# FFN work reordered around the recurrent step on the tensor, scalar and vector queues

A Trainium2 kernel in raw Bass, reviewed for correctness before it was run.

## The reference

~~~python
import numpy as np
import jax
import jax.numpy as jnp
def _softmax(x, axis=-1):
    return jax.nn.softmax(x, axis=axis)
def _gelu(x):
    return jax.nn.gelu(x, approximate=True)
def _silu(x):
    return jax.nn.silu(x)
def _sigmoid(x):
    return jax.nn.sigmoid(x)
def _layernorm(x, axis=-1, eps=1e-05):
    m = jnp.mean(x, axis=axis, keepdims=True)
    v = jnp.var(x, axis=axis, keepdims=True)
    return (x - m) / jnp.sqrt(v + eps)
def _scatter_add(tgt, idx, src, axis=0):
    return tgt.at[idx].add(src)
def _segment_sum(src, seg, n):
    return jax.ops.segment_sum(src, seg, n)
kernel_name = 'mk_adaln_ffn_d1_seqx_r8_eb8bde'
def setup_inputs(seed: int=0):
    np.random.seed(seed)
    _w = jnp.asarray
    def _rec_inputs():
        import jax
        import jax.numpy as jnp
        _rk = jax.random.key(seed)
        x = -1.394e-06 + 0.9999 * jax.random.normal(jax.random.fold_in(_rk, 1), (128, 32, 256), jnp.float32)
        _lenS = 32 - jax.random.randint(jax.random.fold_in(_rk, 7), (128,), 0, max(1, 32 // 4) + 1, jnp.int32)
        _lenS2 = 32 - jax.random.randint(jax.random.fold_in(_rk, 8), (128,), 0, max(1, 32 // 4) + 1, jnp.int32)
        cond_2048 = -0.00499425 + 1.0058 * jax.random.normal(jax.random.fold_in(_rk, 11), (128, 256), jnp.float32)
        return (x, cond_2048)
    x, cond_2048 = _rec_inputs()
    def _L0_cond_setup():
        import jax, jax.numpy as jnp
        import numpy as np
        B, T, D = (16, 128, 256)
        key = jax.random.key(seed)
        k0, k1, k2, k3 = jax.random.split(key, 4)
        scale = 1.0 / np.sqrt(D)
        return {'initial_state': jax.random.normal(k0, (B, D), jnp.float32), 'inputs': jax.random.normal(k1, (B, T, D), jnp.float32), 'W_ih': jax.random.normal(k2, (D, 3 * D), jnp.float32) * scale, 'W_hh': jax.random.normal(k3, (D, 3 * D), jnp.float32) * scale, 'b_ih': jnp.zeros((3 * D,), jnp.float32), 'b_hh': jnp.zeros((3 * D,), jnp.float32)}
    _L0_cond_all = _L0_cond_setup()
    _L0_cond_in = {k: v for k, v in _L0_cond_all.items() if k in ('W_ih', 'W_hh', 'b_ih', 'b_hh')}
    del _L0_cond_all
    def _L0_ffn_setup():
        import jax, jax.numpy as jnp
        import numpy as np
        GROUP_SIZE = 64
        def ternary_quant(w_fp32, g=GROUP_SIZE):
            w = w_fp32.astype(jnp.bfloat16)
            w_g = w.reshape(-1, g)
            scale = jnp.clip(jnp.mean(jnp.abs(w_g), axis=-1, keepdims=True), 1e-08, None)
            q = jnp.clip(jnp.round(w_g / scale), -1, 1)
            w_hat = (q * scale).reshape(w.shape)
            return w + jax.lax.stop_gradient(w_hat - w)
        def rms_norm(x):
            eps = jnp.finfo(x.dtype).eps.astype(jnp.float32)
            xf = x.astype(jnp.float32)
            inv = jax.lax.rsqrt(jnp.mean(xf * xf, axis=-1, keepdims=True) + eps)
            return (xf * inv).astype(x.dtype)
        key = jax.random.key(seed)
        k1, k2, k3 = jax.random.split(key, 3)
        B, S, D = (2, 256, 256)
        H = 4 * D
        x = jax.random.normal(k1, (B, S, D), dtype=jnp.float32).astype(jnp.bfloat16)
        w_gate_up = jax.random.normal(k2, (2 * H, D), dtype=jnp.float32) * 0.02
        w_proj = jax.random.normal(k3, (D, H), dtype=jnp.float32) * 0.02
        return {'x': x, 'w_gate_up': w_gate_up, 'w_proj': w_proj}
    _L0_ffn_all = _L0_ffn_setup()
    _L0_ffn_in = {k: v for k, v in _L0_ffn_all.items() if k in ('w_gate_up', 'w_proj')}
    del _L0_ffn_all
    return {'x': x, 'cond_2048': cond_2048, 'L0_cond_W_ih': _L0_cond_in['W_ih'], 'L0_cond_W_hh': _L0_cond_in['W_hh'], 'L0_cond_b_ih': _L0_cond_in['b_ih'], 'L0_cond_b_hh': _L0_cond_in['b_hh'], 'L0_ffn_w_gate_up': _L0_ffn_in['w_gate_up'], 'L0_ffn_w_proj': _L0_ffn_in['w_proj']}
def reference(x, cond_2048, L0_cond_W_ih, L0_cond_W_hh, L0_cond_b_ih, L0_cond_b_hh, L0_ffn_w_gate_up, L0_ffn_w_proj):
    import jax
    import jax.numpy as jnp
    def _L0_cond_ref(initial_state, inputs, W_ih, W_hh, b_ih, b_hh):
        import jax, jax.numpy as jnp
        import numpy as np
        B, T, D = (16, 128, 256)
        def cell(h, x):
            gi = x @ W_ih + b_ih
            gh = h @ W_hh + b_hh
            i_r, i_z, i_n = jnp.split(gi, 3, axis=-1)
            h_r, h_z, h_n = jnp.split(gh, 3, axis=-1)
            r = jax.nn.sigmoid(i_r + h_r)
            z = jax.nn.sigmoid(i_z + h_z)
            n = jnp.tanh(i_n + r * h_n)
            h_new = (1.0 - z) * n + z * h
            return (h_new, h_new)
        xs = jnp.swapaxes(inputs, 0, 1)
        _, hs = jax.lax.scan(cell, initial_state, xs)
        return jnp.swapaxes(hs, 0, 1)
    def _L0_ffn_ref(x, w_gate_up, w_proj):
        import jax, jax.numpy as jnp
        import numpy as np
        GROUP_SIZE = 64
        def ternary_quant(w_fp32, g=GROUP_SIZE):
            w = w_fp32.astype(jnp.bfloat16)
            w_g = w.reshape(-1, g)
            scale = jnp.clip(jnp.mean(jnp.abs(w_g), axis=-1, keepdims=True), 1e-08, None)
            q = jnp.clip(jnp.round(w_g / scale), -1, 1)
            w_hat = (q * scale).reshape(w.shape)
            return w + jax.lax.stop_gradient(w_hat - w)
        def rms_norm(x):
            eps = jnp.finfo(x.dtype).eps.astype(jnp.float32)
            xf = x.astype(jnp.float32)
            inv = jax.lax.rsqrt(jnp.mean(xf * xf, axis=-1, keepdims=True) + eps)
            return (xf * inv).astype(x.dtype)
        wq_gu = ternary_quant(w_gate_up)
        gu = jnp.einsum('bsd,hd->bsh', x, wq_gu)
        gate, up = jnp.split(gu, 2, axis=-1)
        h = jax.nn.silu(gate) * up
        hn = rms_norm(h)
        wq_p = ternary_quant(w_proj)
        return jnp.einsum('bsh,dh->bsd', hn, wq_p)
    x = x + _L0_ffn_ref(_L0_cond_ref(cond_2048, x, L0_cond_W_ih, L0_cond_W_hh, L0_cond_b_ih, L0_cond_b_hh), L0_ffn_w_gate_up, L0_ffn_w_proj)
    return x
_drawn_inputs = setup_inputs
def setup_inputs(seed=0):
    import zlib
    import numpy as np
    out = dict(_drawn_inputs(seed))
    spreads = {'L0_cond_b_ih': (0.0, 0.1), 'L0_cond_b_hh': (0.0, 0.1)}
    factors = {}
    for name, (base, spread) in spreads.items():
        noise = np.random.default_rng([zlib.crc32(name.encode()), seed]).standard_normal(out[name].shape)
        drawn = base * np.exp(spread * noise) if base else spread * noise
        out[name] = jnp.asarray(drawn.astype(out[name].dtype))
    for name, factor in factors.items():
        out[name] = (out[name] * factor).astype(out[name].dtype)
    return out
~~~

## The kernel before

This version passed the check below.

~~~python
from contextlib import ExitStack
import concourse.bass as bass
from concourse import mybir
ALU = mybir.AluOpType
ACT = mybir.ActivationFunctionType
F32 = mybir.dt.float32
F32R = mybir.dt.float32r
BF16 = mybir.dt.bfloat16
P = 128
KD = 2
GS = 4
QG = 64
EPS = 2.0 ** -23
RING = 4
PE_BEFORE = [["C6", "G0", "in", "C7", "S"], ["G2", "U2", "in", "D0"],
             ["G4", "U4", "in", "D2"], ["G6", "U6", "in", "G7", "U7"]]
PE_AFTER = [["U0", "n", "G1", "U1"], ["n", "G3", "U3", "D1"], ["n", "G5", "U5", "D3"], ["n", "D4", "D5"]]
PE_ALONE = ["G0", "C6", "U0", "C7", "S", "G1", "U1", "G2", "U2", "D0", "G3", "U3", "D1", "G4", "U4", "D2",
            "G5", "U5", "D3", "G6", "U6", "D4", "G7", "U7", "D5", "D6", "D7", "T"]
def f32(ap):
    return ap.bitcast(F32)
def gru_ffn(nc, x, x_t, cond, cond_t, w_ih, w_hh, b_ih, b_hh, w_gate_up_t, w_proj_t, out):
    B, T, D = x.shape
    H = w_proj_t.shape[0]
    HT = H // P
    NG = T // GS
    G3 = 3 * D
    assert B == P and D == KD * P and HT == 8 and w_gate_up_t.shape[1] == 2 * H and GS == 4
    with ExitStack() as ctx:
        def sb(name, shape, dt=F32):
            return ctx.enter_context(nc.sbuf_tensor(name, shape, dt))
        def psum(name, shape):
            return ctx.enter_context(nc.psum_tensor(name, shape, F32))
        def sem(name):
            return ctx.enter_context(nc.semaphore(name))
        ps_rz = psum("ps_rz", [P, 512])
        ps_n = psum("ps_n", [P, 512])
        ps_gate = psum("ps_gate", [P, 2, 512])
        ps_up = psum("ps_up", [P, 512])
        ps_out = psum("ps_out", [P, GS, D])
        ps_hT = psum("ps_hT", [P, KD, P])
        x_all = sb("x_all", [P, T, D])
        xT_all = sb("xT_all", [P, KD, T, P])
        cT = sb("cT", [P, KD, P])
        xT_hi = sb("xT_hi", [P, 2, KD, P], F32R)
        xT_lo = sb("xT_lo", [P, 2, KD, P], F32R)
        wi_hi = sb("wi_hi", [P, KD, G3], F32R)
        wi_lo = sb("wi_lo", [P, KD, G3], F32R)
        wh_hi = sb("wh_hi", [P, KD, G3], F32R)
        wh_lo = sb("wh_lo", [P, KD, G3], F32R)
        b_rz = sb("b_rz", [P, 2, 2 * D])
        bias = sb("bias", [P, 2, 512])
        zeros = sb("zeros", [P, 512], BF16)
        ident = sb("ident", [P, P])
        ones = sb("ones", [P, 1])
        table = sb("table", [P, 1])
        rz = sb("rz", [P, 2 * D])
        r_hn = sb("r_hn", [P, D])
        n_pre = sb("n_pre", [P, D])
        n_act = sb("n_act", [P, D])
        omz = sb("omz", [P, D])
        zh = sb("zh", [P, D])
        omz_n = sb("omz_n", [P, D])
        h_nat = sb("h_nat", [P, 2, D])
        new_hi = sb("new_hi", [P, KD, GS - 1, P], F32R)
        new_lo = sb("new_lo", [P, KD, GS - 1, P], F32R)
        grp_hi = sb("grp_hi", [P, KD, GS, P], F32R)
        grp_lo = sb("grp_lo", [P, KD, GS, P], F32R)
        wguT = sb("wguT", [P, KD, 2 * H], F32R)
        wpT = sb("wpT", [P, HT, D], F32R)
        q_abs = sb("q_abs", [P, 2, 512], BF16)
        q_sign = sb("q_sign", [P, 2, 512], BF16)
        q_mean = sb("q_mean", [P, 2, 512], BF16)
        q_scale = sb("q_scale", [P, 2, 512], BF16)
        q_keep = sb("q_keep", [P, 2, 512], BF16)
        q_sk = sb("q_sk", [P, 2, 512], BF16)
        q_ones = sb("q_ones", [P, P], BF16)
        work = sb("work", [P, 8, 512])
        sg, gsg, hid, hid_sq = (work[:, 2 * i:2 * i + 2, :] for i in range(4))
        hid_hi = sb("hid_hi", [P, RING, 512], F32R)
        hid_lo = sb("hid_lo", [P, RING, 512], F32R)
        sq_sum = sb("sq_sum", [P, 512])
        ms = sb("ms", [P, GS])
        inv = sb("inv", [P, GS])
        minus_half = sb("minus_half", [P, GS])
        o_st = sb("o_st", [P, GS, D])
        wi, wh = (work[:, 4 * i:4 * i + 3, :].rearrange("p j c -> p (j c)")
                  .rearrange("p (k n) -> p k n", k=KD) for i in range(2))
        raw = x_all[:].rearrange("p t d -> p (t d)")
        wgu = raw[:, 0:KD * 2 * H].rearrange("p (k n) -> p k n", k=KD)
        wpj = raw[:, KD * 2 * H:KD * 2 * H + HT * D].rearrange("p (j d) -> p j d", j=HT)
        q_diff, q_mag = (o_st[:, 2 * i:2 * i + 2, :].rearrange("p a c -> p (a c)").bitcast(BF16)
                         .rearrange("p (a c) -> p a c", a=2) for i in range(2))
        ld_x0, ld_x1, ld_xr, ld_x, ld_c, ld_cT, ld_wi, ld_wh, ld_b = (
            sem(n) for n in ("ld_x0", "ld_x1", "ld_xr", "ld_x", "ld_c", "ld_cT", "ld_wi", "ld_wh", "ld_b"))
        ld_w = [sem(f"ld_w{i}") for i in range(5)]
        zeroed, consts = sem("zeroed"), sem("consts")
        wi_hi_ok, wi_ok, wh_hi_ok, wh_ok = sem("wi_hi_ok"), sem("wi_ok"), sem("wh_hi_ok"), sem("wh_ok")
        bias_ok, opened = sem("bias_ok"), sem("opened")
        q_sum = sem("q_sum")
        q_abs_ok, q_sign_ok, q_mean_ok = sem("q_abs_ok"), sem("q_sign_ok"), sem("q_mean_ok")
        q_scale_ok, q_keep_ok, q_sk_ok, q_w_ok = (sem(n) for n in
                                                  ("q_scale_ok", "q_keep_ok", "q_sk_ok", "q_w_ok"))
        q_diff_ok, q_mag_ok = sem("q_diff_ok"), sem("q_mag_ok")
        rz_sum, n_sum, hT = sem("rz_sum"), sem("n_sum"), sem("hT")
        rz_ok, n_ok, h_hi, x_hi = (sem(n) for n in ("rz_ok", "n_ok", "h_hi", "x_hi"))
        rz_seed, n_seed = sem("rz_seed"), sem("n_seed")
        r_hn_ok, n_pre_ok, zh_ok, omz_n_ok, h_ok, h_lo, x_lo = (
            sem(n) for n in ("r_hn_ok", "n_pre_ok", "zh_ok", "omz_n_ok", "h_ok", "h_lo", "x_lo"))
        grp_hi_ok, grp_lo_ok = sem("grp_hi_ok"), sem("grp_lo_ok")
        gate, up = sem("gate"), sem("up")
        sg_ok, hid_hi_ok, hid_sq_ok = sem("sg_ok"), sem("hid_hi_ok"), sem("hid_sq_ok")
        gsg_ok, hid_ok, hid_lo_ok = sem("gsg_ok"), sem("hid_ok"), sem("hid_lo_ok")
        sq_added = sem("sq_added")
        down, sq_tok, ms_ok, inv_ok, o_ok, stored = (
            sem(n) for n in ("down", "sq_tok", "ms_ok", "inv_ok", "o_ok", "stored"))
        def up_bank(G, j):
            return ps_rz if isinstance(G, int) and G == NG - 1 and j % 2 else ps_up
        def state(hi_lo, s):
            new, grp = (new_hi, grp_hi) if hi_lo == "hi" else (new_lo, grp_lo)
            return new[:, :, s, :] if s < GS - 1 else grp[:, :, s, :]
        units = [("gu", k, r) for r in (0, HT) for k in range(KD)]
        units += [("gu", k, r) for r in (4, HT + 4) for k in range(KD)]
        units += [("pj", 0, j) for j in range(0, HT, 2)]
        NU = len(units)
        row_tiles = (0, HT, 4, HT + 4)
        prep_units = {0: [(2, 3), (4, 5), (6, 7), (8, 9)], 1: [(10, 11), (), (), ()]}
        FIRST_LATE = 10
        def q_sum_bank(u):
            i = 2 * (u % 2)
            return ps_out[:, i:i + 2, :].rearrange("p a d -> p (a d)")
        def unit_part(u, gate_up, proj):
            kind, k, r = units[u]
            if kind == "gu":
                return gate_up[:, k, r * P:(r + 4) * P]
            return proj[:, r:r + 2, :].rearrange("p j d -> p (j d)")
        block = ctx.enter_context(nc.Block())
        @block.sync
        def _(sp):
            gu = w_gate_up_t.rearrange("(k p) n -> p k n", p=P)
            xt = x_t.rearrange("(k p) t b -> p k t b", p=P)
            def load_gate_up(i):
                cols = slice(row_tiles[i] * P, (row_tiles[i] + 4) * P)
                sp.dma_start(wgu[:, :, cols], gu[:, :, cols]).then_inc(ld_w[i], 16)
            sp.dma_start(wi, w_ih.rearrange("(k p) n -> p k n", p=P)).then_inc(ld_wi, 16)
            sp.dma_start(xT_all[:, :, 0:2, :], xt[:, :, 0:2, :]).then_inc(ld_x0, 16)
            for i, b in enumerate((b_ih, b_hh)):
                row = b.rearrange("(o n) -> o n", o=1).to_broadcast([P, G3])
                sp.dma_start(b_rz[:, i, :], row[:, 0:2 * D]).then_inc(ld_b, 16)
                sp.dma_start(bias[:, 1, i * D:(i + 1) * D], row[:, 2 * D:G3]).then_inc(ld_b, 16)
            sp.dma_start(cT[:], cond_t.rearrange("(k p) b -> p k b", p=P)).then_inc(ld_cT, 16)
            sp.dma_start(wh, w_hh.rearrange("(k p) n -> p k n", p=P)).then_inc(ld_wh, 16)
            sp.dma_start(h_nat[:, 1, :], cond).then_inc(ld_c, 16)
            load_gate_up(0)
            sp.dma_start(xT_all[:, :, 2:2 * GS, :], xt[:, :, 2:2 * GS, :]).then_inc(ld_x1, 16)
            for i in range(1, 4):
                load_gate_up(i)
            sp.dma_start(wpj, w_proj_t.rearrange("(j p) d -> p j d", p=P)).then_inc(ld_w[4], 16)
            sp.dma_start(xT_all[:, :, 2 * GS:T, :], xt[:, :, 2 * GS:T, :]).then_inc(ld_xr, 16)
            sp.wait_ge(q_sign_ok, NU)
            sp.dma_start(x_all[:], x).then_inc(ld_x, 16)
            def store(G):
                sp.wait_ge(o_ok, G + 1)
                sp.dma_start(out[:, bass.ts(G, GS), :], o_st[:]).then_inc(stored, 16)
            with sp.Fori(0, NG) as G:
                store(G)
            sp.wait_ge(stored, 16 * NG)
        @block.gpsimd
        def _(pool):
            nc.gpsimd.memset(zeros[:], 0.0).then_inc(zeroed, 1)
            nc.gpsimd.memset(q_ones[:], 0.0).then_inc(zeroed, 1)
            nc.gpsimd.memset(ident[:], 0.0).then_inc(zeroed, 1)
            nc.gpsimd.memset(ones[:], 1.0).then_inc(consts, 1)
            nc.gpsimd.memset(minus_half[:], -0.5).then_inc(consts, 1)
            pool.wait_ge(zeroed, 3)
            nc.gpsimd.affine_select(out=ident[:], in_=ident[:], compare_op=ALU.not_equal, fill=1.0,
                                    base=0, pattern=[[-1, P]], channel_multiplier=1).then_inc(consts, 1)
            for h in range(P // QG):
                pool.wait_ge(consts, 3 + h)
                block_ones = q_ones[h * QG:(h + 1) * QG, h * QG:(h + 1) * QG]
                nc.gpsimd.memset(block_ones, 1.0).then_inc(consts, 1)
            pool.wait_ge(consts, 5)
            pool.wait_ge(ld_b, 64)
            nc.gpsimd.tensor_tensor(bias[:, 0, :], b_rz[:, 0, :], b_rz[:, 1, :],
                                    ALU.add).then_inc(bias_ok, 1)
            def straight_through(u):
                b = u % 2
                pool.wait_ge(q_scale_ok, u + 1)
                if u >= 2:
                    pool.wait_ge(q_w_ok, u - 1)
                nc.gpsimd.tensor_tensor(q_diff[:, b], q_scale[:, b], q_abs[:, b],
                                        ALU.subtract).then_inc(q_diff_ok, 1)
                pool.wait_ge(q_diff_ok, u + 1)
                nc.gpsimd.tensor_tensor(q_mag[:, b], q_abs[:, b], q_diff[:, b],
                                        ALU.add).then_inc(q_mag_ok, 1)
            for u in range(FIRST_LATE):
                straight_through(u)
            def tile(G, j):
                n = 8 * G + j
                pool.wait_ge(hid_hi_ok, n + 1)
                nc.gpsimd.tensor_tensor(hid_lo[:, j % RING], hid[:, j % 2], f32(hid_hi[:, j % RING]),
                                        ALU.subtract).then_inc(hid_lo_ok, 1)
                if j:
                    pool.wait_ge(hid_sq_ok, n + 1)
                    if j > 1:
                        pool.wait_ge(sq_added, 7 * G + j - 1)
                    nc.gpsimd.tensor_tensor(sq_sum[:], sq_sum[:], hid_sq[:, j % 2],
                                            ALU.add).then_inc(sq_added, 1)
            def finish(G):
                pool.wait_ge(ms_ok, G + 1)
                nc.gpsimd.tensor_tensor(inv[:], ms[:], minus_half[:], ALU.pow).then_inc(inv_ok, 1)
            def iteration(g, carry):
                if carry:
                    tile(g - 2, 7)
                    finish(g - 2)
                for j in range(HT - 1):
                    if isinstance(g, int) and g == 1 and j == 0:
                        straight_through(FIRST_LATE)
                    tile(g - 1, j)
                    if isinstance(g, int) and g == 1 and j == 0:
                        straight_through(FIRST_LATE + 1)
            iteration(1, False)
            with pool.Fori(2, NG) as g:
                iteration(g, True)
            iteration(NG, True)
            finish(NG - 1)
        @block.scalar
        def _(act):
            def rz_gates(t):
                act.wait_ge(rz_sum, t + 1)
                nc.scalar.activation(rz[:], ps_rz[:], ACT.Sigmoid).then_inc(rz_ok, 1)
            def seed_rz(t):
                if isinstance(t, int) and t == 0:
                    act.wait_ge(opened, 2)
                else:
                    act.wait_ge(rz_ok, t)
                nc.scalar.copy(ps_rz[:], bias[:, 0, :]).then_inc(rz_seed, 1)
            def seed_n(t):
                if not (isinstance(t, int) and t == 0):
                    act.wait_ge(n_pre_ok, t)
                nc.scalar.copy(ps_n[:], bias[:, 1, :]).then_inc(n_seed, 1)
            def n_gate(t):
                act.wait_ge(n_pre_ok, t + 1)
                nc.scalar.activation(n_act[:], n_pre[:], ACT.Tanh).then_inc(n_ok, 1)
            def state_hi(t, s):
                act.wait_ge(hT, t + 1)
                nc.scalar.copy(state("hi", s), ps_hT[:]).then_inc(h_hi, 1)
            def input_hi(t, b):
                nc.scalar.copy(xT_hi[:, b], xT_all[:, :, t, :]).then_inc(x_hi, 1)
            def silu_part(G, j):
                act.wait_ge(gate, 8 * G + j + 1)
                nc.scalar.activation(sg[:, j % 2], ps_gate[:, j % 2], ACT.Sigmoid).then_inc(sg_ok, 1)
            def hidden_parts(G, j):
                act.wait_ge(hid_ok, 8 * G + j + 1)
                nc.scalar.copy(hid_hi[:, j % RING], hid[:, j % 2]).then_inc(hid_hi_ok, 1)
                if j == 0:
                    if not (isinstance(G, int) and G == 0):
                        act.wait_ge(sq_tok, G)
                    nc.scalar.activation(sq_sum[:], hid[:, 0], ACT.Square).then_inc(hid_sq_ok, 1)
                    return
                if j >= 3:
                    act.wait_ge(sq_added, 7 * G + j - 2)
                elif not (isinstance(G, int) and G == 0):
                    act.wait_ge(sq_added, 7 * G)
                nc.scalar.activation(hid_sq[:, j % 2], hid[:, j % 2], ACT.Square).then_inc(hid_sq_ok, 1)
            def q_abs_of(u):
                b = u % 2
                kind, _, r = units[u]
                act.wait_ge(ld_w[row_tiles.index(r) if kind == "gu" else 4], 16)
                if u >= 2:
                    act.wait_ge(q_mag_ok, u - 1)
                    act.wait_ge(q_keep_ok, u - 1)
                nc.scalar.activation(q_abs[:, b], unit_part(u, wgu, wpj), ACT.Abs).then_inc(q_abs_ok, 1)
            def q_signs(u):
                b = u % 2
                if u >= 2:
                    act.wait_ge(q_sk_ok, u - 1)
                nc.scalar.activation(q_sign[:, b], unit_part(u, wgu, wpj), ACT.Sign).then_inc(q_sign_ok, 1)
            def q_means(u):
                b = u % 2
                act.wait_ge(q_sum, u + 1)
                if u >= 2:
                    act.wait_ge(q_scale_ok, u - 1)
                nc.scalar.activation(q_mean[:, b], q_sum_bank(u), ACT.Copy,
                                     scale=1.0 / QG).then_inc(q_mean_ok, 1)
            act.wait_ge(consts, 1)
            nc.scalar.activation(table[:], ones[:], ACT.Sigmoid)
            act.wait_ge(ld_wi, 16)
            for k in range(KD):
                nc.scalar.copy(wi_hi[:, k], wi[:, k]).then_inc(wi_hi_ok, 1)
            act.wait_ge(ld_x0, 16)
            input_hi(0, 0)
            act.wait_ge(bias_ok, 1)
            seed_rz(0)
            seed_n(0)
            act.wait_ge(ld_cT, 16)
            nc.scalar.copy(state("hi", GS - 1), cT[:]).then_inc(h_hi, 1)
            act.wait_ge(ld_wh, 16)
            for k in range(KD):
                nc.scalar.copy(wh_hi[:, k], wh[:, k]).then_inc(wh_hi_ok, 1)
            input_hi(1, 1)
            q_abs_of(0)
            q_abs_of(1)
            q_signs(0)
            q_signs(1)
            q_means(0)
            q_means(1)
            def iteration(g, ffn, carry):
                for s in range(GS):
                    t = GS * g + s
                    last = isinstance(g, int) and g == NG - 1
                    units_now = prep_units[g][s] if isinstance(g, int) and g in prep_units else ()
                    if ffn and s:
                        hidden_parts(g - 1, 2 * s - 1)
                    elif carry:
                        hidden_parts(g - 2, 7)
                    rz_gates(t)
                    if isinstance(g, int) and g == 0 and s == 0:
                        act.wait_ge(ld_x1, 16)
                    if isinstance(g, int) and g == 1 and s == 2:
                        act.wait_ge(ld_xr, 16)
                    if not (last and s == 3):
                        seed_rz(t + 1)
                    if not (last and s >= 2):
                        input_hi(t + 2, s % 2)
                    n_gate(t)
                    if not (last and s == 3):
                        seed_n(t + 1)
                    if not ffn:
                        for u in units_now:
                            q_abs_of(u)
                        for u in units_now:
                            q_signs(u)
                    elif units_now:
                        q_abs_of(units_now[0])
                        q_signs(units_now[0])
                    if ffn:
                        silu_part(g - 1, 2 * s)
                        if s == 3:
                            silu_part(g - 1, 7)
                    if ffn and units_now:
                        q_means(units_now[0])
                    state_hi(t, s)
                    if s == 3:
                        nc.scalar.copy(grp_hi[:, :, 0:3, :], f32(new_hi[:])).then_inc(grp_hi_ok, 1)
                    if not ffn:
                        for u in units_now:
                            q_means(u)
                    for u in units_now[1:] if ffn else ():
                        q_abs_of(u)
                        q_signs(u)
                        if u == units_now[1]:
                            hidden_parts(g - 1, 2 * s)
                        q_means(u)
                    if ffn:
                        if len(units_now) < 2:
                            hidden_parts(g - 1, 2 * s)
                        if s < 3:
                            silu_part(g - 1, 2 * s + 1)
            iteration(0, False, False)
            iteration(1, True, False)
            with act.Fori(2, NG - 1) as g:
                iteration(g, True, True)
            iteration(NG - 1, True, True)
            hidden_parts(NG - 2, 7)
            for j in range(HT):
                silu_part(NG - 1, j)
                if j:
                    hidden_parts(NG - 1, j - 1)
            hidden_parts(NG - 1, HT - 1)
        @block.vector
        def _(dve):
            def candidate(t, s):
                dve.wait_ge(rz_ok, t + 1)
                nc.vector.tensor_scalar(omz[:], rz[:, D:2 * D], -1.0, 1.0, ALU.mult, ALU.add)
                nc.vector.tensor_tensor(zh[:], rz[:, D:2 * D], h_nat[:, (s + 1) % 2, :],
                                        ALU.mult).then_inc(zh_ok, 1)
                dve.wait_ge(n_sum, t + 1)
                nc.vector.tensor_tensor(r_hn[:], rz[:, 0:D], ps_n[:, D:2 * D], ALU.mult).then_inc(r_hn_ok, 1)
                dve.wait_ge(r_hn_ok, t + 1)
                nc.vector.tensor_tensor(n_pre[:], r_hn[:], ps_n[:, 0:D], ALU.add).then_inc(n_pre_ok, 1)
            def new_state(t, s):
                dve.wait_ge(n_ok, t + 1)
                dve.wait_ge(zh_ok, t + 1)
                nc.vector.tensor_tensor(omz_n[:], omz[:], n_act[:], ALU.mult).then_inc(omz_n_ok, 1)
                dve.wait_ge(omz_n_ok, t + 1)
                nc.vector.tensor_tensor(h_nat[:, s % 2, :], omz_n[:], zh[:], ALU.add).then_inc(h_ok, 1)
            def state_lo(t, s):
                dve.wait_ge(h_hi, t + 2)
                nc.vector.tensor_tensor(state("lo", s), ps_hT[:], f32(state("hi", s)),
                                        ALU.subtract).then_inc(h_lo, 1)
            def input_lo(t, b):
                dve.wait_ge(x_hi, t + 1)
                nc.vector.tensor_tensor(xT_lo[:, b], xT_all[:, :, t, :], f32(xT_hi[:, b]),
                                        ALU.subtract).then_inc(x_lo, 1)
            def gated(G, j):
                dve.wait_ge(sg_ok, 8 * G + j + 1)
                nc.vector.tensor_tensor(gsg[:, j % 2], sg[:, j % 2], ps_gate[:, j % 2],
                                        ALU.mult).then_inc(gsg_ok, 1)
            def hidden(G, j):
                n = 8 * G + j
                dve.wait_ge(gsg_ok, n + 1)
                dve.wait_ge(up, n + 1)
                if not (isinstance(G, int) and n < 2):
                    dve.wait_ge(hid_sq_ok, n - 1)
                    dve.wait_ge(hid_lo_ok, n - 1)
                nc.vector.tensor_tensor(hid[:, j % 2], gsg[:, j % 2], up_bank(G, j)[:],
                                        ALU.mult).then_inc(hid_ok, 1)
            def mean_square(G):
                dve.wait_ge(sq_tok, G + 1)
                nc.vector.tensor_scalar(ms[:], ps_gate[:, 1, 0:GS], 1.0 / H, EPS, ALU.mult,
                                        ALU.add).then_inc(ms_ok, 1)
            def rows_out(G):
                dve.wait_ge(down, G + 1)
                dve.wait_ge(inv_ok, G + 1)
                if not (isinstance(G, int) and G == 0):
                    dve.wait_ge(stored, 16 * G)
                for s in range(GS):
                    last = nc.vector.scalar_tensor_tensor(
                        out=o_st[:, s, :], in0=ps_out[:, s, :], scalar=inv[:, s:s + 1],
                        in1=x_all[:, GS * G + s, :], op0=ALU.mult, op1=ALU.add)
                last.then_inc(o_ok, 1)
            def quantise(*us):
                for u in us:
                    dve.wait_ge(q_mean_ok, u + 1)
                    if u >= 2:
                        dve.wait_ge(q_diff_ok, u - 1)
                    nc.vector.tensor_scalar(q_scale[:, u % 2], q_mean[:, u % 2], 1e-8, None,
                                            ALU.max).then_inc(q_scale_ok, 1)
                for u in us:
                    dve.wait_ge(q_scale_ok, u + 1)
                    nc.vector.scalar_tensor_tensor(out=q_keep[:, u % 2], in0=q_scale[:, u % 2],
                                                   scalar=257.0 / 512.0, in1=q_abs[:, u % 2], op0=ALU.mult,
                                                   op1=ALU.is_lt).then_inc(q_keep_ok, 1)
                for u in us:
                    dve.wait_ge(q_keep_ok, u + 1)
                    dve.wait_ge(q_sign_ok, u + 1)
                    nc.vector.tensor_tensor(q_sk[:, u % 2], q_keep[:, u % 2], q_sign[:, u % 2],
                                            ALU.mult).then_inc(q_sk_ok, 1)
            def signed(u):
                b = u % 2
                dve.wait_ge(q_mag_ok, u + 1)
                dve.wait_ge(q_sk_ok, u + 1)
                nc.vector.tensor_tensor(unit_part(u, wguT, wpT), q_mag[:, b], q_sk[:, b], ALU.mult).then_inc(q_w_ok, 1)
            for k in range(KD):
                dve.wait_ge(wi_hi_ok, k + 1)
                nc.vector.tensor_tensor(wi_lo[:, k], wi[:, k], f32(wi_hi[:, k]), ALU.subtract).then_inc(wi_ok, 1)
            input_lo(0, 0)
            dve.wait_ge(h_hi, 1)
            nc.vector.tensor_tensor(state("lo", GS - 1), cT[:], f32(state("hi", GS - 1)),
                                    ALU.subtract).then_inc(h_lo, 1)
            for k in range(KD):
                dve.wait_ge(wh_hi_ok, k + 1)
                nc.vector.tensor_tensor(wh_lo[:, k], wh[:, k], f32(wh_hi[:, k]), ALU.subtract).then_inc(wh_ok, 1)
            input_lo(1, 1)
            dve.wait_ge(ld_c, 16)
            quantise(0)
            quantise(1)
            def iteration(g, ffn, carry):
                late = [0, 1] if isinstance(g, int) and g == 0 else []
                if isinstance(g, int) and g == 1:
                    late = list(prep_units[0][-1])
                for s in range(GS):
                    t = GS * g + s
                    last = isinstance(g, int) and g == NG - 1
                    units_now = prep_units[g][s] if isinstance(g, int) and g in prep_units else ()
                    if ffn and s:
                        gated(g - 1, 2 * s - 1)
                        hidden(g - 1, 2 * s - 1)
                    candidate(t, s)
                    if not (last and s >= 2):
                        input_lo(t + 2, s % 2)
                    new_state(t, s)
                    for u in late:
                        signed(u)
                    late = []
                    if ffn:
                        gated(g - 1, 2 * s)
                        if s:
                            hidden(g - 1, 2 * s)
                        if s == 3:
                            gated(g - 1, 7)
                            hidden(g - 1, 7)
                    if carry and s == 0:
                        mean_square(g - 2)
                    if ffn and units_now:
                        quantise(units_now[0])
                    state_lo(t, s)
                    if s == 3:
                        nc.vector.tensor_copy(grp_lo[:, :, 0:3, :], f32(new_lo[:])).then_inc(grp_lo_ok, 1)
                    if ffn and s == 0:
                        hidden(g - 1, 0)
                        for u in units_now[1:]:
                            signed(u - 1)
                            quantise(u)
                            late = [u]
                    else:
                        quantise(*units_now)
                        late = units_now
                    if carry and s == 0:
                        rows_out(g - 2)
            iteration(0, False, False)
            dve.wait_ge(ld_xr, 16)
            iteration(1, True, False)
            dve.wait_ge(ld_x, 16)
            with dve.Fori(2, NG - 1) as g:
                iteration(g, True, True)
            iteration(NG - 1, True, True)
            for j in range(HT):
                gated(NG - 1, j)
                hidden(NG - 1, j)
                if j == 0:
                    mean_square(NG - 2)
                if j == 1:
                    rows_out(NG - 2)
            dve.wait_ge(hid_hi_ok, HT * NG)
            dve.wait_ge(hid_lo_ok, HT * NG - 1)
            nc.vector.tensor_tensor(hid_lo[:, (HT - 1) % RING], hid[:, (HT - 1) % 2],
                                    f32(hid_hi[:, (HT - 1) % RING]), ALU.subtract).then_inc(hid_lo_ok, 1)
            dve.wait_ge(hid_sq_ok, HT * NG)
            dve.wait_ge(sq_added, (HT - 1) * NG - 1)
            nc.vector.tensor_tensor(sq_sum[:], sq_sum[:], hid_sq[:, (HT - 1) % 2], ALU.add).then_inc(sq_added, 1)
            mean_square(NG - 1)
            rows_out(NG - 1)
        @block.tensor
        def _(pe):
            def three_passes(dst, hi, lo, w_hi, w_lo, cols, stop):
                for k in range(KD):
                    pe.matmul(dst, hi[:, k, :], w_hi[:, k, cols], start=False, stop=False, skip_group_check=True)
                    pe.matmul(dst, hi[:, k, :], w_lo[:, k, cols], start=False, stop=False, skip_group_check=True)
                for k in range(KD):
                    mm = pe.matmul(dst, lo[:, k, :], w_hi[:, k, cols], start=False, stop=stop and k == KD - 1,
                                   skip_group_check=True)
                return mm
            def input_rz(t, b):
                pe.wait_ge(rz_seed, t + 1)
                pe.wait_ge(x_lo, t + 1)
                three_passes(ps_rz[:], xT_hi[:, b], xT_lo[:, b], wi_hi, wi_lo, slice(0, 512), False)
            def input_n(t, b):
                pe.wait_ge(n_seed, t + 1)
                three_passes(ps_n[:, 0:D], xT_hi[:, b], xT_lo[:, b], wi_hi, wi_lo, slice(512, G3), False)
            def state_product(t, s):
                hi, lo = state("hi", (s - 1) % GS), state("lo", (s - 1) % GS)
                pe.wait_ge(h_hi, t + 1)
                cols = slice(0, 512)
                for k in range(KD):
                    pe.matmul(ps_rz[:], hi[:, k, :], wh_hi[:, k, cols], start=False, stop=False, skip_group_check=True)
                    pe.matmul(ps_rz[:], hi[:, k, :], wh_lo[:, k, cols], start=False, stop=False, skip_group_check=True)
                pe.wait_ge(h_lo, t + 1)
                for k in range(KD):
                    mm = pe.matmul(ps_rz[:], lo[:, k, :], wh_hi[:, k, cols], start=False, stop=(k == KD - 1),
                                   skip_group_check=True)
                mm.then_inc(rz_sum, 1)
                three_passes(ps_n[:, D:2 * D], hi, lo, wh_hi, wh_lo, slice(512, G3), True).then_inc(n_sum, 1)
            def transpose_state(t, s):
                pe.wait_ge(h_ok, t + 1)
                for k in range(KD):
                    mm = pe.transpose(ps_hT[:, k, :], h_nat[:, s % 2, k * P:(k + 1) * P], ident[:])
                mm.then_inc(hT, 1)
            def hidden_product(bank, G, j, row_tile, signal):
                for k in range(KD):
                    w = wguT[:, k, row_tile * P:(row_tile + 1) * P]
                    for i, part in enumerate((grp_hi, grp_lo)):
                        mm = pe.matmul(bank, w, part[:, k].rearrange("p s b -> p (s b)"),
                                       start=(k == 0 and i == 0), stop=(k == KD - 1 and i == 1))
                mm.then_inc(signal, 1)
            def gate_product(G, j):
                n = 8 * G + j
                if isinstance(G, int) and G == 0 and j in (0, 4):
                    pe.wait_ge(q_w_ok, j + 4)
                if j == 1 and not (isinstance(G, int) and G == 0):
                    pe.wait_ge(ms_ok, G)
                if j == 0:
                    pe.wait_ge(grp_hi_ok, G + 1)
                    pe.wait_ge(grp_lo_ok, G + 1)
                if not (isinstance(G, int) and n < 2):
                    pe.wait_ge(gsg_ok, n - 1)
                hidden_product(ps_gate[:, j % 2], G, j, j, gate)
            def up_product(G, j):
                n = 8 * G + j
                alone = isinstance(G, int) and G == NG - 1
                if alone and j:
                    pe.wait_ge(hid_ok, n - 1)
                elif not (isinstance(G, int) and n < 1):
                    pe.wait_ge(hid_ok, n)
                hidden_product(up_bank(G, j)[:], G, j, HT + j, up)
            def down_product(G, j):
                if isinstance(G, int) and G == 0:
                    pe.wait_ge(q_w_ok, HT + j // 2 + 1)
                    pe.wait_ge(q_mean_ok, NU)
                elif j == 0:
                    pe.wait_ge(o_ok, G)
                for part, ok in ((hid_hi, hid_hi_ok), (hid_lo, hid_lo_ok)):
                    pe.wait_ge(ok, 8 * G + j + 1)
                    for s in range(GS):
                        mm = pe.matmul(ps_out[:, s, :], part[:, j % RING, s * P:(s + 1) * P], wpT[:, j, :],
                                       start=(j == 0 and s % 2 == 0 and part is hid_hi),
                                       stop=(j == HT - 1 and part is hid_lo), skip_group_check=True)
                if j == HT - 1:
                    mm.then_inc(down, 1)
            def token_squares(G):
                pe.wait_ge(sq_added, 7 * (G + 1))
                pe.wait_ge(gsg_ok, 8 * (G + 1))
                for s in range(GS):
                    mm = pe.matmul(ps_gate[:, 1, s:s + 1], sq_sum[:, s * P:(s + 1) * P], ones[:],
                                   start=True, stop=True)
                mm.then_inc(sq_tok, 1)
            def q_group_sums(u):
                b = u % 2
                pe.wait_ge(q_abs_ok, u + 1)
                if u >= 2:
                    pe.wait_ge(q_mean_ok, u - 1)
                pe.matmul(q_sum_bank(u), q_ones[:], q_abs[:, b],
                          start=True, stop=True).then_inc(q_sum, 1)
            def ffn_item(g, item):
                kind, j = item[0], int(item[1:] or 0)
                if kind == "G":
                    gate_product(g - 1, j)
                elif kind == "U":
                    up_product(g - 1, j)
                elif kind == "D":
                    down_product(g - 1, j)
                elif kind == "C":
                    down_product(g - 2, j)
                else:
                    token_squares(g - 2 if kind == "S" else g - 1)
            def iteration(g, ffn, carry):
                for s in range(GS):
                    t = GS * g + s
                    last = isinstance(g, int) and g == NG - 1
                    summed = list(prep_units[g][s]) if isinstance(g, int) and g in prep_units else []
                    state_product(t, s)
                    for item in PE_BEFORE[s]:
                        if item == "in":
                            if not (last and s == 3):
                                input_rz(t + 1, (s + 1) % 2)
                            if ffn and summed:
                                q_group_sums(summed.pop(0))
                        elif ffn and (carry or item[0] not in "CS"):
                            ffn_item(g, item)
                    transpose_state(t, s)
                    if not ffn:
                        for u in summed:
                            q_group_sums(u)
                    for item in PE_AFTER[s]:
                        if item == "n":
                            if not (last and s == 3):
                                input_n(t + 1, (s + 1) % 2)
                        elif ffn:
                            ffn_item(g, item)
                        if ffn and summed:
                            q_group_sums(summed.pop(0))
            pe.wait_ge(consts, 5)
            for bank in (ps_rz, ps_n):
                pe.matmul(bank[:], q_ones[:], zeros[:], start=True, stop=True).then_inc(opened, 1)
            pe.wait_ge(wi_ok, KD)
            input_rz(0, 0)
            input_n(0, 0)
            pe.wait_ge(wh_ok, KD)
            q_group_sums(0)
            q_group_sums(1)
            iteration(0, False, False)
            iteration(1, True, False)
            with pe.Fori(2, NG - 1) as g:
                iteration(g, True, True)
            iteration(NG - 1, True, True)
            pe.wait_ge(rz_ok, T)
            for item in PE_ALONE:
                ffn_item(NG, item)
_INS = [('x', (0, 1, 2)), ('x', (2, 1, 0)), ('cond_2048', (0, 1)), ('cond_2048', (1, 0)),
        ('L0_cond_W_ih', (0, 1)), ('L0_cond_W_hh', (0, 1)), ('L0_cond_b_ih', (0,)), ('L0_cond_b_hh', (0,)),
        ('L0_ffn_w_gate_up', (1, 0)), ('L0_ffn_w_proj', (1, 0))]
_OUTS = [((128, 32, 256), 'float32')]
def kernel(**inputs):
    import numpy as _np
    import concourse.bacc as _bacc
    from concourse import mybir as _mybir
    from concourse.bass_utils import run_bass_kernel_spmd as _run
    nc = _bacc.Bacc("TRN2", target_bir_lowering=False, num_devices=1)
    arrays, args = {}, []
    for i, (name, axes) in enumerate(_INS):
        a = _np.ascontiguousarray(_np.transpose(inputs[name], axes))
        arrays[f"in_{i}_{name}_dram"] = a
        args.append(nc.dram_tensor(f"in_{i}_{name}_dram", a.shape, _mybir.dt.from_np(a.dtype), kind="ExternalInput").ap())
    for i, (shape, dtype) in enumerate(_OUTS):
        dt = _mybir.dt.from_np(_np.dtype(dtype))
        args.append(nc.dram_tensor(f"out_{i}_dram", shape, dt, kind="ExternalOutput").ap())
    gru_ffn(nc, *args)
    r = _run(nc, [arrays], core_ids=[0])
    got = tuple(r.results[0][f"out_{i}_dram"] for i in range(len(_OUTS)))
    return got[0]
~~~

## The change

The change shortens the critical path of the GRU step by moving feed-forward work of the previous group out of its way. On the tensor engine the last up projection of a group now follows the state transpose and the next input's n product. On the scalar engine the odd hidden tiles 1, 3 and 5 are processed after the gates and the re-seeding of the PSUM banks. On the vector engine the last hidden product follows the low half of the state and the group copy, so the next step's operands are ready sooner.

~~~diff
--- before.py
+++ after.py
@@ -12,10 +12,10 @@
 QG = 64
 EPS = 2.0 ** -23
 RING = 4
 PE_BEFORE = [["C6", "G0", "in", "C7", "S"], ["G2", "U2", "in", "D0"],
-             ["G4", "U4", "in", "D2"], ["G6", "U6", "in", "G7", "U7"]]
-PE_AFTER = [["U0", "n", "G1", "U1"], ["n", "G3", "U3", "D1"], ["n", "G5", "U5", "D3"], ["n", "D4", "D5"]]
+             ["G4", "U4", "in", "D2"], ["G6", "U6", "in", "G7"]]
+PE_AFTER = [["U0", "n", "G1", "U1"], ["n", "G3", "U3", "D1"], ["n", "G5", "U5", "D3"], ["n", "U7", "D4", "D5"]]
 PE_ALONE = ["G0", "C6", "U0", "C7", "S", "G1", "U1", "G2", "U2", "D0", "G3", "U3", "D1", "G4", "U4", "D2",
             "G5", "U5", "D3", "G6", "U6", "D4", "G7", "U7", "D5", "D6", "D7", "T"]
 def f32(ap):
     return ap.bitcast(F32)
@@ -309,11 +309,9 @@
                 for s in range(GS):
                     t = GS * g + s
                     last = isinstance(g, int) and g == NG - 1
                     units_now = prep_units[g][s] if isinstance(g, int) and g in prep_units else ()
-                    if ffn and s:
-                        hidden_parts(g - 1, 2 * s - 1)
-                    elif carry:
+                    if carry and s == 0:
                         hidden_parts(g - 2, 7)
                     rz_gates(t)
                     if isinstance(g, int) and g == 0 and s == 0:
                         act.wait_ge(ld_x1, 16)
@@ -325,8 +323,10 @@
                         input_hi(t + 2, s % 2)
                     n_gate(t)
                     if not (last and s == 3):
                         seed_n(t + 1)
+                    if ffn and s:
+                        hidden_parts(g - 1, 2 * s - 1)
                     if not ffn:
                         for u in units_now:
                             q_abs_of(u)
                         for u in units_now:
@@ -479,16 +479,17 @@
                         if s:
                             hidden(g - 1, 2 * s)
                         if s == 3:
                             gated(g - 1, 7)
-                            hidden(g - 1, 7)
                     if carry and s == 0:
                         mean_square(g - 2)
                     if ffn and units_now:
                         quantise(units_now[0])
                     state_lo(t, s)
                     if s == 3:
                         nc.vector.tensor_copy(grp_lo[:, :, 0:3, :], f32(new_lo[:])).then_inc(grp_lo_ok, 1)
+                        if ffn:
+                            hidden(g - 1, 7)
                     if ffn and s == 0:
                         hidden(g - 1, 0)
                         for u in units_now[1:]:
                             signed(u - 1)
~~~

## The check

The check is the build for the chip, then a run in the instruction-level simulator with its race detector on. The run must end, and the outputs must be finite and agree with the reference within bounds. The ways it can end:

A. it passes
B. a data race: two accesses to the same memory (SBUF, PSUM or DRAM) that nothing orders, a PSUM bank conflict among them
C. a semaphore race: a wait that different increments can meet, or an increment or clear that is not ordered with a wait and can change what the wait sees
D. deadlock or hang: instructions wait on each other for ever, whether the build finds the cycle, the simulator stops, or the run times out
E. NaN or inf turns up in an output or on the way
F. wrong values: finite, but they differ from the reference by more than the check allows
G. a read of memory that was never written or still holds another tile's data, or an access out of bounds
H. the build refuses the kernel: no space, an operand or instruction that the hardware rules do not allow, or a check of the builder such as low-precision accumulation
I. the chip stops the program with an error

## The review, before the run

**Group state buffers, `grp_hi` and `grp_lo` (least trust).** In iteration g the items `G0..G7` and `U0..U7` are products for group g-1. Each reads all four slots through `part[:, k].rearrange("p s b -> p (s b)")`. The same buffers are single-copy and are refilled for group g at s = 3 of the same iteration:
- `state("hi", 3)` is `grp_hi[:, :, 3, :]`, written by ACT in `state_hi` after only `act.wait_ge(hT, t + 1)`.
- ACT then writes slots 0 to 2 with the `grp_hi[:, :, 0:3, :]` copy.
- DVE writes `grp_lo` slot 3 in `state_lo` after `dve.wait_ge(h_hi, t + 2)`, then slots 0 to 2.

None of these writes waits for a semaphore that says that the group's readers have finished. The only protection was PE order for `grp_hi`. `U7` stood before `transpose_state(t, 3)`, and PE matmuls complete in program order (the Trainium skill, "TensorE: Matmul & The Clock Gate"). So `hT` at t + 1 implied that every read of the old group was done.

Now s = 3 runs `G6, U6, in, G7`, the transpose, `n, U7, D4, D5`. `U7` is issued after the increment that releases the writers.

Take g = 1, the first iteration with FFN work, so t = 7. `hT` reaches 8, and ACT may write `grp_hi[:, :, 3, :]` with the state of step 7. PE meanwhile runs six matmuls of `input_n(8)` and then `up_product(0, 7)`, which should read the state of step 3 there.

A chain from `U7` to the writers does not exist. Before `state_hi`, ACT waits for hidden tile 5 and gates 6 and 7. Before `state_lo`, DVE runs `hidden(6)` and `gated(7)`. None of these needs `up` at 8. DVE's `hidden(0, 7)`, which does need it, was itself moved after the `grp_lo` copy.

The reverse chain is absent too: `U7` waits on `hid_ok`, and `input_n` on `n_seed`, never on `h_hi` or `grp_hi_ok`. Read and write are unordered, for both halves, in every iteration from 1 to NG-1. `G7` stays before the transpose and is safe. `PE_ALONE` is safe because no further state is written.

**`hid_hi`/`hid_lo` ring of 4.** Tile j reuses the slot of j-4, guarded by PE order of `D(j-4)` before `U(j)`. `U7` still follows `D3`; the next `U0` and `U1` follow `D4` and `D5`; `U2` and `U3` follow `C6` and `C7`. Safe.

**`hid`, `hid_sq`, `sq_sum`.** `hidden(7)` waits for `hid_sq_ok` and `hid_lo_ok` of tile 5; ACT now produces the first after `seed_n`, and GpSimd the second after ACT's `hid_hi_ok`. The `sq_added` thresholds still match 7 increments per group. `sq_sum` still waits on `sq_tok`. Safe.

**`gsg`, `sg`, `ps_gate`, `ps_up`.** `gated(7)` waits for `sg_ok`, which ACT raises there after its wait for `hid_ok` of tile 5, and the next `gated(1)` waits for one that ACT raises after its wait for `hid_ok` of tile 7, so `gsg` slot 1 is free each time. The next `U0` waits `hid_ok` at 8G, which covers `hidden(7)`. Safe.

**Deadlock.** `D1`, `D3` and `D5` need tiles 1, 3 and 5, which ACT runs straight after `seed_n`; the PE item `n` before them needs that same seed. `U7` needs `hidden(6)`, which DVE runs before `state_lo`. `state_hi` needs `silu` 7, whose `G7` is still before the transpose. Next iteration, `hidden_parts(g - 2, 7)` needs `hidden(7)`, already issued at the end of the previous one. No cycle found.

**Counts, operands, initialisation.** Each signal is still incremented once per tile or step, the loop bounds are unchanged, and no shape or dtype changes. Iteration 0 is untouched, and `grp` is fully written before group 0 is read.

**Numerics.** Without a race report, an up tile of hidden rows would mix two groups' states and the result would be finite but wrong.

Chances: A 2%, B 91%, C 1%, D 2%, E 0.5%, F 2%, G 0.5%, H 0.5%, I 0.5%.
Forecast: B

## The result

The version failed with a data race.

~~~text
RaceCondition: Single-core race (core 0)
READ(grp_hi) without proper synchronization with prior op WRITE(grp_hi) which is Activation instruction #115, but this READ is only synchronized with Activation instructions through #113.
Prior Instruction I-566 : ACT TensorCopy wait:S[hT]>=8 out=[dt.float32r@grp_hi_set+384:[[1024, 128], [512, 2], [1, 128]]] in=[dt.float32@ps_hT_set:[[256, 128], [1, 256]]]  update:S[h_hi]++1
Current Instruction I-2094 :  PE Matmult wait:S[hid_ok]>=7 out=[dt.float32@ps_up_set:[[512, 128], [1, 512]]] in=[dt.float32r@grp_hi_set:[[1024, 128], [1, 512]], dt.float32r@wguT_set+1920:[[4096, 128], [1, 128]]] start_tensor_calc=True stop_tensor_calc=False tile_size=(128, 128) tile_position=(0, 0) 
~~~

## The repair

A later version passed the same check. Against the failing version:

~~~diff
--- before.py
+++ after.py
@@ -13,8 +13,8 @@
 EPS = 2.0 ** -23
 RING = 4
 PE_BEFORE = [["C6", "G0", "in", "C7", "S"], ["G2", "U2", "in", "D0"],
-             ["G4", "U4", "in", "D2"], ["G6", "U6", "in", "G7"]]
-PE_AFTER = [["U0", "n", "G1", "U1"], ["n", "G3", "U3", "D1"], ["n", "G5", "U5", "D3"], ["n", "U7", "D4", "D5"]]
+             ["G4", "U4", "in", "D2"], ["G6", "U6", "in", "G7", "D4", "U7"]]
+PE_AFTER = [["U0", "n", "G1", "U1"], ["n", "G3", "U3", "D1"], ["n", "G5", "U5", "D3"], ["n", "D5"]]
 PE_ALONE = ["G0", "C6", "U0", "C7", "S", "G1", "U1", "G2", "U2", "D0", "G3", "U3", "D1", "G4", "U4", "D2",
             "G5", "U5", "D3", "G6", "U6", "D4", "G7", "U7", "D5", "D6", "D7", "T"]
 def f32(ap):
@@ -480,6 +480,7 @@
                             hidden(g - 1, 2 * s)
                         if s == 3:
                             gated(g - 1, 7)
+                            hidden(g - 1, 7)
                     if carry and s == 0:
                         mean_square(g - 2)
                     if ffn and units_now:
@@ -487,8 +488,6 @@
                     state_lo(t, s)
                     if s == 3:
                         nc.vector.tensor_copy(grp_lo[:, :, 0:3, :], f32(new_lo[:])).then_inc(grp_lo_ok, 1)
-                        if ffn:
-                            hidden(g - 1, 7)
                     if ffn and s == 0:
                         hidden(g - 1, 0)
                         for u in units_now[1:]:
~~~

## Which parts matter

Each of these was run through the same check:

- only the part of the repair at lines 16 to 17 (from `["G4", "U4", "in", "D2"], ["G6", "U6", "in", "G7"]]`) of the failing version: passed the check
- only the part of the repair at lines 483 to 483 (from `if carry and s == 0:`) of the failing version: failed with a data race, as before
- only the part of the repair at lines 490 to 491 (from `if ffn:`) of the failing version: failed with a data race, as before

## Why

The fault is the move of `"U7"` from `PE_BEFORE[3]` to `PE_AFTER[3]`. In iteration g, `U7` is `up_product(g - 1, 7)`. It reads all four slots of `grp_hi` and `grp_lo`, which hold group g-1 and exist in one copy. `transpose_state(t, 3)` stands between the two lists. Its `mm.then_inc(hT, 1)` is what lets ACT refill slot 3 for group g.

The tool names both sides:
- The reader has `wguT_set+1920`, and 1920 / 128 = 15 = HT + 7, so it is `U7`. The offset within `wguT` belongs to k = 0, and the other operand is `grp_hi`, so it is the first matmul of the product. Its wait `S[hid_ok]>=7` is `pe.wait_ge(hid_ok, n)` with n = 7, hence G = 0 and g = 1.
- The writer has `wait:S[hT]>=8`, so t = 7, the s = 3 step of g = 1. Its output `grp_hi_set+384` is 3 × 128, slot 3. This is `state_hi(7, 3)`.

Both hang off the same transpose. PE issues the transpose of step 7, then `input_n(8)`, then `U7`. ACT writes slot 3 once `hT` is 8. Nothing makes that write wait for `U7`, and nothing makes `U7` wait for that write.

The limit "through #113" fits the code. ACT's last instructions there are `silu_part(0, 6)`, `silu_part(0, 7)` and the state copy, with one wait each. If the copy is #115, then #113 is the activation for tile 6. `U7` reaches back to it because `hid_ok` at 7 comes from `hidden(0, 6)`, which follows `gated(0, 6)`. DVE runs `gated(0, 7)` only after `hidden(0, 6)`, so activation 7 and the copy lie outside that chain. That numbering is read off the code, not printed.

The repair that counts is at lines 16 to 17; alone it passed. It puts `"D4", "U7"` after `"G7"`, before the transpose. PE finishes matmuls in program order, so `hT` at t + 1 now says that every read of the old group is done. ACT waits for `hT`, and DVE's `grp_lo` write waits for `h_hi`, which follows. This restores the missing order and does not just quiet the checker.

The other two parts put `hidden(g - 1, 7)` back before `state_lo`. Each alone failed with the data race as before, and the passing run of lines 16 to 17 leaves that call late. So its place is not the cause.

Line 483 alone leaves two calls of `hidden(g - 1, 7)`, and lines 490 to 491 alone leave none in the iteration. Those runs show only that a data race remains. An early `hidden(g - 1, 7)` does make DVE wait for `up` before it writes `grp_lo`, but ACT's write of `grp_hi` is not held by it.

`U7` and `D4` moved in one part, so no run separates them. `D4` neither reads nor writes the group state, and the version before the change passed with `D4` after the transpose. Moving `U7` alone should therefore be enough (not run).

The report covers only slot 3 of `grp_hi` in g = 1. The races on slots 0 to 2, on `grp_lo` and in later iterations follow from the code and were not reported.

## On a chip

It could do harm: ACT and PE are separate instruction streams ordered only by semaphores (the Trainium skill, "Trainium Architecture — The Big Picture"), so ACT can overwrite slot 3 while PE is still in `input_n(8)` or streaming `U7`, and the up tile would then be computed partly or wholly from the wrong group's states, which nothing in the kernel checks. Whether the overlap happens in a given run depends on timing, and no chip run is shown.

## The review in hindsight

The review was right on the letter and on the place. The deciding step was asking what had protected the single-copy group buffers and finding, for `grp_hi`, no wait on the readers: "The only protection was PE order." From there it worked g = 1, t = 7, `hT` at 8 and `up_product(0, 7)`, the same pair of accesses that the tool printed.

It then checked both directions, from `U7` to the writers and from the writers to `U7`, before calling the accesses unordered. It also noted that `G7` stays before the transpose and is safe, which agrees with the repair leaving `G7` where it was.

It mentioned that the moved `hidden(0, 7)` no longer orders DVE behind `up` at 8. Of the group buffers that concerns `grp_lo` only, and the run of line 483 alone, which adds the early call but keeps the late one, still failed with a data race. No real flaw shows in the argument.

## What to carry to other kernels

When an instruction is moved across another that increments a semaphore, list every buffer whose reuse that semaphore permits, and check whether the moved instruction reads one of them. Program order on the engine before the increment may be the only guard, with no wait that names it. A wait that reaches back to an earlier instruction of the other engine does not cover that engine's later write, as the tool's "only synchronized with Activation instructions through #113" shows. Here the cure was to put the last reader back before the increment, on an engine whose matmuls complete in program order: that part alone passed, while each of the two parts that touch the consumer's call failed alone.
